# A change to a kernel

A Trainium2 kernel in Tile for eight cores. Each change is traced through the code before it is run; then its result is given, and at the end why.

## The inputs

From the reference program:

~~~python
kernel_name = 'mk_decoder_postln_d1_seqx_r4_f30bfd'
~~~

The reference program's inputs, by name, type and shape, before any split over the cores:

~~~text
x: bfloat16 [4, 512, 256]
ctx_1024: bfloat16 [4, 64, 256]
L0_attn_w_q: bfloat16 [256, 256]
L0_attn_w_k: bfloat16 [256, 256]
L0_attn_w_v: bfloat16 [256, 256]
L0_attn_w_o: bfloat16 [256, 256]
L0_xattn_wq: bfloat16 [256, 256]
L0_xattn_bq: bfloat16 [256]
L0_xattn_wk: bfloat16 [256, 256]
L0_xattn_bk: bfloat16 [256]
L0_xattn_wv: bfloat16 [256, 256]
L0_xattn_bv: bfloat16 [256]
L0_xattn_wo: bfloat16 [256, 256]
L0_xattn_bo: bfloat16 [256]
L0_ffn_router_w: bfloat16 [8, 256]
L0_ffn_w1: bfloat16 [8, 1024, 256]
L0_ffn_w2: bfloat16 [8, 256, 1024]
~~~

## The kernel

This version passes the check below.

~~~python
import concourse.bass as bass
import concourse.tile as tile
from concourse import mybir
from concourse.libnrt import PhysicalAddress, fabric_of
from concourse.masks import make_identity
BF = mybir.dt.bfloat16
F32 = mybir.dt.float32
I32 = mybir.dt.int32
ALU = mybir.AluOpType
ACT = mybir.ActivationFunctionType
AX = mybir.AxisListType
ET = mybir.EngineType
EIGHT = ("core_a", "core_b", "hbm")
FOUR = ("core_a", "core_b")
def input_shard_spec():
    return {
        "x": (FOUR, None, None),
        "ctx_1024": (FOUR, None, None),
        "L0_ffn_w1": (EIGHT, None, None),
        "L0_ffn_w2": (EIGHT, None, None),
    }
def kernel(tc, ins, outs):
    nc = tc.nc
    out = outs[0]
    x, ctx = ins["x"], ins["ctx_1024"]
    half = nc.sync.partition_id() % 2
    V, A, G, PE = nc.vector, nc.scalar, nc.gpsimd, nc.tensor
    ALONE = 4
    with tc.tile_pool(name="w", bufs=1) as W, tc.tile_pool(name="s", bufs=2) as S, tc.tile_pool(name="e", bufs=12) as E, \
            tc.tile_pool(name="h", bufs=6) as H, tc.tile_pool(name="p", bufs=1, space=bass.MemoryType.PSUM) as P:
        def psS():
            return P.tile([128, 1024], F32, name="ps_s", tag="s", bufs=2)
        def psM(dt=F32):
            return P.tile([128, 512 if dt == F32 else 1024], dt, name="ps_m", tag="m", bufs=2)
        def psO(dt=F32):
            return P.tile([128, 512 if dt == F32 else 1024], dt, name="ps_o", tag="o", bufs=1)
        def psA():
            return P.tile([128, 512], F32, name="ps_a", tag="a", bufs=1)
        def psL(dt=F32):
            return P.tile([128, 1024 if dt == F32 else 2048], dt, name="ps_l", tag="s", bufs=2)
        xin = W.tile([128, 4, 256], BF, name="xin")
        xown = W.tile([128, 2, 256], BF, name="xown")
        sw = W.tile([128, 4, 2, 256], BF, name="sw")
        xw = W.tile([128, 4, 2, 256], BF, name="xw")
        w1n = W.tile([128, 8, 256], BF, name="w1n")
        w2n = W.tile([128, 2, 1024], BF, name="w2n")
        ctxn = W.tile([64, 256], BF, name="ctxn")
        rwn = W.tile([8, 256], BF, name="rwn")
        bqk = W.tile([128, 2, 2], BF, name="bqk")
        bv = W.tile([1, 256], BF, name="bv")
        bo = W.tile([1, 256], BF, name="bo")
        def ldw(eng, dst, i, n):
            eng.dma_start(out=dst[:, i], in_=ins[n].rearrange("(c p) d -> p c d", p=128))
        ldw(A, sw, 1, "L0_attn_w_k")
        ldw(A, sw, 0, "L0_attn_w_q")
        for i in range(2):
            nc.sync.dma_start(out=xin[:, 2 * i:2 * i + 2, :], in_=x[0, 256 * i:256 * i + 256, :].rearrange("(c p) d -> p c d", p=128))
        A.preload_act_table_set("natural_log_exp_and_others")
        A.dma_start(out=w1n[:], in_=ins["L0_ffn_w1"][0].rearrange("(c p) d -> p c d", p=128))
        nc.sync.dma_start(out=w2n[:], in_=ins["L0_ffn_w2"][0].rearrange("(c p) d -> p c d", p=128))
        ldw(nc.sync, sw, 2, "L0_attn_w_v")
        ldw(nc.sync, sw, 3, "L0_attn_w_o")
        nc.sync.dma_start(out=xown[:], in_=x[0, bass.ds(half * 256, 256), :].rearrange("(c p) d -> p c d", p=128))
        nc.sync.dma_start(out=ctxn[:], in_=ctx[0])
        for i, n in ((1, "k"), (2, "v"), (0, "q"), (3, "o")):
            nc.sync.dma_start(out=xw[:, i], in_=ins["L0_xattn_w" + n].rearrange("(c p) d -> p c d", p=128))
        for i, n in enumerate(("q", "k")):
            nc.sync.dma_start(out=bqk[:, i], in_=ins["L0_xattn_b" + n].rearrange("(c p) -> p c", p=128))
        nc.sync.dma_start(out=bv[:], in_=ins["L0_xattn_bv"].rearrange("(o d) -> o d", o=1))
        nc.sync.dma_start(out=bo[:], in_=ins["L0_xattn_bo"].rearrange("(o d) -> o d", o=1))
        nc.sync.dma_start(out=rwn[:], in_=ins["L0_ffn_router_w"][:, :])
        kc = W.tile([1, 6], I32, name="kc")
        for i, v in enumerate((1, 128, 2, 8, 4, 256)):
            V.memset(kc[:, i:i + 1], v)
        junk = W.tile([128, 512], BF, name="junk")
        V.memset(junk[:], 0.0)
        def warm(ps, n, lhsT, rhs):
            for _ in range(n):
                PE.matmul(ps, lhsT, rhs, start=True, stop=True)
        ident = W.tile([128, 128], BF, name="ident")
        make_identity(nc, ident[:])
        pi = W.tile([128, 1], I32, name="pi")
        G.iota(pi[:], pattern=[[0, 1]], base=0, channel_multiplier=1)
        cg = W.tile([128, 8], F32, name="cg")
        G.iota(cg[:], pattern=[[1, 8]], base=0, channel_multiplier=0, allow_small_or_imprecise_dtypes=True)
        pg = W.tile([128, 1], I32, name="pg")
        V.tensor_scalar(pg[:], pi[:], 4, None, op0=ALU.logical_shift_right)
        pgf = W.tile([128, 1], F32, name="pgf")
        V.tensor_copy(pgf[:], pg[:])
        rowm = W.tile([128, 8], F32, name="rowm")
        V.tensor_scalar(rowm[:], cg[:], pgf[:], None, op0=ALU.is_equal)
        par1 = W.tile([128, 1], I32, name="par1")
        V.tensor_scalar(par1[:], pg[:], 1, None, op0=ALU.bitwise_and)
        msk = W.tile([128, 2], F32, name="msk")
        V.tensor_copy(msk[:, 1:2], par1[:])
        V.tensor_scalar(msk[:, 0:1], par1[:], -1.0, 1.0, op0=ALU.mult, op1=ALU.add)
        shift = W.tile([128, 1], F32, name="shift")
        G.memset(shift[:], -76.0)
        nhalf = W.tile([128, 1], F32, name="nhalf")
        G.memset(nhalf[:], -0.5)
        epst = W.tile([128, 1], F32, name="epst")
        G.memset(epst[:], 1e-5)
        va = W.tile([128, 4, 16, 17], BF, name="va")
        G.memset(va[:, :, :, 16:17], 1.0)
        ones = W.tile([128, 128], BF, name="ones")
        G.memset(ones[:], 1.0)
        v2b = W.tile([128, 8, 2, 17], BF, name="v2b")
        G.memset(v2b[:], 0.0)
        G.memset(v2b[0:64, :, 0, 16:17], 1.0)
        G.memset(v2b[64:128, :, 1, 16:17], 1.0)
        ebase = W.tile([128, 8], F32, name="ebase")
        G.memset(ebase[:], 2.718281828459045)
        tri = W.tile([128, 128], F32, name="tri")
        G.iota(tri[:], pattern=[[1, 128]], base=0, channel_multiplier=-1, allow_small_or_imprecise_dtypes=True)
        ups = W.tile([128, 128], BF, name="ups")
        G.tensor_scalar(ups[:], tri[:], 0.0, None, op0=ALU.is_gt)
        iof = W.tile([128, 128], F32, name="iof")
        G.iota(iof[:], pattern=[[1, 128]], base=1, channel_multiplier=0, allow_small_or_imprecise_dtypes=True)
        io1 = W.tile([128, 128], BF, name="io1")
        G.tensor_copy(io1[:], iof[:])
        NY = 3
        ySs = [W.tile([128, 4, 128], BF, name=f"yS{i}") for i in range(NY)]
        for i in range(NY):
            G.memset(ySs[i][:], 0.0)
        xT = W.tile([128, 2, 512], BF, name="xT")
        swT = W.tile([128, 4, 2, 256], BF, name="swT")
        kT = W.tile([128, 2, 2, 512], BF, name="kT")
        qs = W.tile([128, 2, 256], BF, name="qs")
        qz = W.tile([128, 2, 4, 256], BF, name="qz")
        V.memset(qz[:, 0].rearrange("p a b -> p (a b)"), 0.0)
        G.memset(qz[:, 1].rearrange("p a b -> p (a b)"), 0.0)
        rec = W.tile([128, 4, 16], F32, name="rec")
        ctxT = W.tile([128, 2, 64], BF, name="ctxT")
        rwT = W.tile([128, 2, 8], BF, name="rwT")
        k2T = W.tile([128, 2, 64], BF, name="k2T")
        k2b = W.tile([128, 2, 8, 64], BF, name="k2b")
        bqf = W.tile([128, 2, 2], F32, name="bqf")
        x2 = W.tile([128, 2, 256], BF, name="x2")
        Pm = W.tile([128, 2, 8, 128], BF, name="Pm")
        ws = W.tile([128, 2, 8], F32, name="ws")
        GT = W.tile([128, 2, 8, 128], BF, name="GT")
        xg = W.tile([128, 8, 4, 128], BF, name="xg")
        wown = [W.tile([128, 2048], BF, name=f"wown{i}") for i in range(2)]
        wall = [W.tile([128, 8, 2048], BF, name=f"wall{i}") for i in range(2)]
        res = W.tile([128, 2, 256], BF, name="res")
        rall = [W.tile([128, 8, 256], BF, name=f"rall{t}") for t in range(2)]
        def transposes(ps, srcs, w=128):
            for i, s in enumerate(srcs):
                p = s.shape[0]
                PE.transpose(ps[:s.shape[1], i * w:i * w + p], s, ident[:p, :p])
        def swtr(i, copy):
            ps = psM(BF)
            transposes(ps, [sw[:, i, t, c * 128:(c + 1) * 128] for c in range(2) for t in range(2)])
            copy(swT[:, i].rearrange("p c d -> p (c d)"), ps[:, 0:512])
        def xtr(i, copy):
            ps = psL(BF)
            transposes(ps, [xin[:, 2 * i + t, c * 128:(c + 1) * 128] for c in range(2) for t in range(2)])
            copy(xT[:, :, i * 256:i * 256 + 256], ps[:, 0:512].rearrange("p (c q) -> p c q", c=2))
        pqs = {}
        def qproj(c):
            pqs[c] = pq = psO()
            for k in range(2):
                PE.matmul(pq[:, 0:256], swT[:, 0, k, c * 128:(c + 1) * 128], xT[:, k, bass.ds(qoff, 256)], start=k == 0, stop=k == 1)
            if c == 0:
                for j in range(2):
                    r = slice(32 * j, 32 * j + 32)
                    V.tensor_copy(qz[r, c, j, 0:128], pq[r, 0:128])
            V.tensor_copy(qs[:, c, :], pq[:, 0:256])
            for j in (2, 3) if c == 0 else range(4):
                r = slice(32 * j, 32 * j + 32)
                V.tensor_copy(qz[r, c, j, :], qs[r, c, :])
        def kproj(c):
            pk = psM()
            for k in range(2):
                PE.matmul(pk[:], swT[:, 1, k, c * 128:(c + 1) * 128], xT[:, k, :], start=k == 0, stop=k == 1)
            for par in range(2):
                if c:
                    V.tensor_scalar(kT[:, c, par, :], pk[:], msk[:, par:par + 1], None, op0=ALU.mult)
                else:
                    A.activation(kT[:, c, par, :], pk[:], ACT.Copy, scale=msk[:, par:par + 1])
        def qrest():
            for j in range(2):
                r = slice(32 * j, 32 * j + 32)
                V.tensor_copy(qz[r, 0, j, 128:256], qs[r, 0, 128:256])
        es = {}
        pos_ = {}
        def scores(i):
            t, c, par, jj = i >> 3, (i >> 2) & 1, (i >> 1) & 1, i & 1
            ps = psS()
            for kt in range(4):
                PE.matmul(ps[:, kt * 256:kt * 256 + 256].rearrange("p (j q) -> p j q", j=2), kT[:, c, par, kt * 128:(kt + 1) * 128],
                          qz[:, c, 2 * jj:2 * jj + 2, t * 128:(t + 1) * 128], start=True, stop=True)
            e = E.tile([128, 4, 2, 128], BF, name="e")
            A.activation(e[:].rearrange("p a b c -> p (a b c)"), ps[:], ACT.Exp, scale=0.25, bias=shift[:])
            es[i] = e
        def norm(po, a, t, kind, h0, n):
            v = po.rearrange("p (h d) -> p h d", d=17)
            r = rec[:, kind * 2 + t, h0:h0 + n]
            V.reciprocal(r, v[:, :, 16])
            V.tensor_tensor(a.rearrange("p (h d) -> p h d", d=16), v[:, :, 0:16], r.unsqueeze(2).to_broadcast([128, n, 16]), op=ALU.mult)
        at = [S.tile([128, 256], BF, name="at") for _ in range(2)]
        aT = [S.tile([128, 2, 128], BF, name="aT") for _ in range(2)]
        def av(i):
            t, c, par, jj = i >> 3, (i >> 2) & 1, (i >> 1) & 1, i & 1
            if i % 4 == 0:
                pos_[t, c] = psA()
            po = pos_[t, c]
            for j2 in range(2):
                h = 4 * jj + 2 * j2 + par
                for kt in range(4):
                    PE.matmul(po[:, h * 17:h * 17 + 17], es[i][:, kt, j2, :], va[:, kt, c * 8 + h, :], start=kt == 0, stop=kt == 3)
            if i % 4 == 3:
                norm(po[:, 0:136], at[t][:, c * 128:(c + 1) * 128], t, 0, c * 8, 8)
        def avT(t, c):
            pt = psO(BF)
            transposes(pt, [at[t][:, c * 128:(c + 1) * 128]])
            V.tensor_copy(aT[t][:, c, :], pt[:, 0:128])
        def ln(src, dst, on_act):
            for _ in ln_parts(src, dst, on_act):
                pass
        def ln_parts(src, dst, on_act, act_applies=False):
            st = S.tile([128, 6], F32, name="ln_st")
            V.bn_stats(st[:], src)
            mv = S.tile([128, 2], F32, name="ln_mv")
            V.bn_aggr(mv[:], st[:])
            rs = S.tile([128, 1], F32, name="ln_rs")
            if on_act:
                A.activation(rs[:], mv[:, 1:2], ACT.Ln, bias=epst[:])
                A.activation(rs[:], rs[:], ACT.Exp, scale=-0.5)
            else:
                V.tensor_scalar(rs[:], mv[:, 1:2], 1e-5, None, op0=ALU.add)
                G.tensor_tensor(rs[:], rs[:], nhalf[:], op=ALU.pow)
            yield
            if act_applies:
                nb = S.tile([128, 1], F32, name="ln_nb")
                V.tensor_scalar(nb[:], mv[:, 0:1], rs[:], -1.0, op0=ALU.mult, op1=ALU.mult)
                A.activation(dst, src, ACT.Identity, scale=rs[:], bias=nb[:])
            else:
                V.tensor_scalar(dst, src, mv[:, 0:1], rs[:], op0=ALU.subtract, op1=ALU.mult)
        def gates(t, pe):
            zs = S.tile([128, 1], F32, name="zs")
            wr = S.tile([128, 8], BF, name="wr")
            V.tensor_reduce(zs[:], pe[:], axis=AX.X, op=ALU.add)
            V.reciprocal(zs[:], zs[:])
            V.tensor_scalar(wr[:], pe[:], zs[:], None, op0=ALU.mult)
            yield
            pw = psO() if t else psM()
            for e in range(8):
                PE.matmul(pw[:, e:e + 1], Pm[:, t, e, :], wr[:, e:e + 1], start=True, stop=True)
            if t == 0 and om:
                pf = pw[0:1, 8:9]
                PE.matmul(pf, om.pop()[:], ones[:, 0:1], start=True, stop=True)
                V.tensor_scalar(bad[:], pf, 127.5, None, op0=ALU.is_lt)
            V.tensor_copy(ws[:, t, :], pw[:, 0:8])
            yield
            for g in range(0, 8, 4 if t else 8):
                es = range(g, g + (4 if t else 8))
                pt = psO(BF) if t else psL(BF)
                transposes(pt, [Pm[:, t, e, :] for e in es])
                (V.tensor_copy if t else A.copy)(GT[:, t, g:es[-1] + 1].rearrange("p a b -> p (a b)"), pt[:, 0:len(es) * 128])
                yield
        def chain(t, slow=False):
            pool = psL if t else psM
            late = psO if t else psM
            ps = pool()
            PE.matmul(ps[:, 0:256], ident[:], xown[:, t, :], start=True, stop=False)
            for k in range(2):
                PE.matmul(ps[:, 0:256], aT[t][:, k, :], swT[:, 3, k, :], start=False, stop=k == 1)
            x1 = S.tile([128, 256], BF, name="x1")
            seen[t] = aT[t][:, 1, :]
            ln(ps[:, 0:256], x1[:], slow or t == 1)
            yield
            pt = pool(BF)
            transposes(pt, [x1[:, 0:128], x1[:, 128:256]])
            x1T = S.tile([128, 2, 128], BF, name="x1T")
            V.tensor_copy(x1T[:].rearrange("p a b -> p (a b)"), pt[:, 0:256])
            seen[t] = x1[:, 0:128]
            yield
            pq = pool()
            for c in range(2):
                for k in range(2):
                    PE.matmul(pq[:, c * 128:c * 128 + 128], xw[:, 0, k, c * 128:(c + 1) * 128], x1T[:, k, :], start=k == 0, stop=k == 1)
            q2T = S.tile([128, 2, 128], BF, name="q2T")
            e2 = S.tile([128, 8, 128], BF, name="e2")
            e2s[t] = e2
            seen[t] = x1T[:, 1, :]
            for c in range(2):
                V.tensor_scalar(q2T[:, c, :], pq[:, c * 128:c * 128 + 128], bqf[:, 0, c:c + 1], None, op0=ALU.add)
            yield
            for c in range(2):
                px = pool()
                if slow:
                    PE.matmul(px[:, 0:512], q2T[:, c, :], k2b[:, c].rearrange("p a b -> p (a b)"), start=True, stop=True)
                    pxv = px[:, 0:512].rearrange("p (h k) -> p h k", h=8)
                    mx = S.tile([128, 8], F32, name="mx")
                    V.tensor_reduce(mx[:], pxv, axis=AX.X, op=ALU.max)
                    d = S.tile([128, 8, 64], F32, name="d", bufs=1)
                    V.tensor_tensor(d[:], pxv, mx[:].unsqueeze(2).to_broadcast([128, 8, 64]), op=ALU.subtract)
                    ex = S.tile([128, 512], BF, name="ex", bufs=1)
                    A.activation(ex[:], d[:].rearrange("p a b -> p (a b)"), ACT.Exp, scale=0.25)
                    px = psO(BF)
                    transposes(px, [ex[:, j * 128:(j + 1) * 128] for j in range(4)])
                    V.tensor_copy(e2[:, c * 4:c * 4 + 4, :].rearrange("p a b -> p (a b)"), px[:, 0:512])
                    continue
                for j in range(4):
                    PE.matmul(px[:, j * 128:j * 128 + 128], k2b[:, c, 2 * j:2 * j + 2, :].rearrange("p a b -> p (a b)"), q2T[:, c, :], start=True, stop=True)
                A.activation(e2[:, c * 4:c * 4 + 4, :].rearrange("p a b -> p (a b)"), px[:, 0:512], ACT.Exp, scale=0.25)
            yield
            po = late()
            for cj in range(8):
                PE.matmul(po[:, cj * 34:cj * 34 + 34], e2[:, cj, :], v2b[:, cj].rearrange("p a b -> p (a b)"), start=True, stop=True)
            seen[t] = e2[:, 7, :]
            a2 = S.tile([128, 256], BF, name="a2")
            norm(po[:, 0:272], a2[:], t, 1, 0, 16)
            yield
            pt = late(BF)
            transposes(pt, [a2[:, 0:128], a2[:, 128:256]])
            a2T = S.tile([128, 2, 128], BF, name="a2T")
            V.tensor_copy(a2T[:].rearrange("p a b -> p (a b)"), pt[:, 0:256])
            seen[t] = a2[:, 0:128]
            yield
            ps = late()
            PE.matmul(ps[:, 0:256], ident[:], x1[:], start=True, stop=False)
            PE.matmul(ps[:, 0:256], ones[0:1, :], bo[:], start=False, stop=False)
            for k in range(2):
                PE.matmul(ps[:, 0:256], a2T[:, k, :], xw[:, 3, k, :], start=False, stop=k == 1)
            seen[t] = a2T[:, 1, :]
            yield from ln_parts(ps[:, 0:256], x2[:, t, :], slow)
            yield
            pt = late(BF)
            transposes(pt, [x2[:, t, 0:128], x2[:, t, 128:256]])
            x2T = S.tile([128, 2, 128], BF, name="x2T")
            V.tensor_copy(x2T[:].rearrange("p a b -> p (a b)"), pt[:, 0:256])
            seen[t] = x2[:, t, 0:128]
            yield
            pr = late()
            for k in range(2):
                PE.matmul(pr[:, 0:8], x2T[:, k, :], rwT[:, k, :], start=k == 0, stop=k == 1)
            seen[t] = x2T[:, 1, :]
            lg = S.tile([128, 8], F32, name="lg")
            V.tensor_copy(lg[:], pr[:, 0:8])
            m8 = S.tile([128, 8], F32, name="m8")
            V.max(m8[:], lg[:])
            cnt = S.tile([128, 8], BF, name="cnt")
            V.tensor_scalar(cnt[:], lg[:], m8[:, 1:2], None, op0=ALU.is_ge)
            pe = S.tile([128, 8], F32, name="pe")
            V.tensor_scalar(pe[:], lg[:], m8[:, 0:1], None, op0=ALU.subtract)
            if slow or t == 0:
                A.activation(pe[:], pe[:], ACT.Exp)
                pes[t] = pe
            else:
                G.tensor_tensor(pe[:], ebase[:], pe[:], op=ALU.pow)
            yield
            pc = late()
            PE.matmul(pc[:, 0:8], ups[:], cnt[:], start=True, stop=True)
            PE.matmul(pc[:, 8:16], ones[:], cnt[:], start=True, stop=True)
            if t:
                V.tensor_tensor(nreg[1][:], pc[0:1, 8:16], c0[:], op=ALU.max)
            else:
                V.tensor_scalar(nreg[0][:], pc[0:1, 8:8 + ALONE], 1.0, None, op0=ALU.max)
                V.tensor_scalar(c0[:, ALONE:], pc[0:1, 8 + ALONE:16], 1.0, None, op0=ALU.max)
            pos = S.tile([128, 8], F32, name="pos")
            V.scalar_tensor_tensor(pos[:], pc[:, 0:8], 1.0, cnt[:], op0=ALU.add, op1=ALU.mult)
            place = lambda e: V.tensor_scalar(Pm[:, t, e, :], io1[:], pos[:, e:e + 1], None, op0=ALU.is_equal)
            order = [*range(ALONE, 8), *range(ALONE)] if t else range(8)
            for e in order[:2]:
                place(e)
            yield
            shapes(t)
            yield
            gate[t] = gates(t, pe)
            ahead = 5 if t == 0 else 0
            for e in order[2:2 + ahead]:
                place(e)
            if ahead:
                yield
            for i, e in enumerate(order):
                if i + 2 + ahead < 8:
                    place(order[i + 2 + ahead])
                pd = psM()
                for k in range(2):
                    w = 128 if e < ALONE else 256
                    PE.matmul(pd[:, k * w:k * w + 128], x2[:, t, k * 128:(k + 1) * 128], Pm[:, t, e, :], start=k == 0, stop=True, skip_group_check=True)
                src = pd[:, 0:2 * w].rearrange("p (k s) -> p k s", k=2)[:, :, 0:128]
                if e < ALONE:
                    dst = xg[:, e, 2 * t:2 * t + 2, :]
                    if t:
                        dst, src = dst.shape_from_register(DR[e]), src.shape_from_register(DR[e])
                else:
                    dst = xg[:, e].rearrange("p (k t) s -> p k t s", k=2)[:, :, t]
                    if t:
                        dst, src = dst.shape_from_register(DR[e]), src.shape_from_register(DR[e])
                (V.tensor_copy if t else A.copy)(dst, src)
                yield
        gate, SR, DR, e2s, pes, seen, hots = {}, {}, {}, {}, {}, {}, []
        zb = W.tile([128, 1], F32, name="zb")
        zj = W.tile([128, 1], F32, name="zj")
        def shapes(t):
            why = "a tile has 128 tokens"
            for et, eng in ((ET.DVE, V), (ET.PE, PE), (ET.Activation, A)):
                one, big, two, eight, four, wide = KC[et]
                _, ns = nc.values_load_multi_w_load_instructions(nreg[t][:], engines=[et], min_val=0, max_val=128, skip_runtime_bounds_check_because=why)
                def regs(first, es, dim):
                    r = [eng.shape_register(first + i) for i in range(len(es))]
                    for g in range(0, len(es), 4):
                        eng.move_shape(r[g:g + 4], [[(one, ns[e]), dim, (one, one), (one, one)] for e in es[g:g + 4]])
                    return dict(zip(es, r))
                alone = {ET.DVE: (big, two), ET.PE: (one, one), ET.Activation: (big, eight)}[et]
                both = {ET.DVE: (big, four), ET.PE: (big, two), ET.Activation: (big, eight)}[et]
                SR[et, t] = regs(4 * t, range(ALONE), alone)
                if t:
                    if et == ET.DVE:
                        DR.update(SR[et, t])
                        DR.update(regs(12, range(ALONE, 8), (wide, two)))
                    SR[et, 2] = regs(8, range(ALONE, 8), both)
        KC = {}
        def consts():
            for et in (ET.PE, ET.Activation, ET.DVE):
                KC[et] = nc.values_load_multi_w_load_instructions(kc[0:1, :], engines=[et], min_val=1, max_val=256, skip_runtime_bounds_check_because="constants")[1]
        c0 = W.tile([1, 8], F32, name="c0")
        G.memset(c0[:], 1.0)
        nreg = [W.tile([1, n], I32, name=f"nreg{n}") for n in (ALONE, 8)]
        def flipw(j, src):
            ps = psO(BF)
            transposes(ps, src)
            V.tensor_copy(wown[j // 2][:, j % 2 * 1024:(j % 2 + 1) * 1024], ps[:])
        def xprep():
            ps = psM(BF)
            for c in range(2):
                PE.transpose(ps[:, c * 64:c * 64 + 64], ctxn[:, c * 128:(c + 1) * 128], ident[0:64, 0:64])
                PE.transpose(ps[:, 128 + c * 8:136 + c * 8], rwn[:, c * 128:(c + 1) * 128], ident[0:8, 0:8])
            V.tensor_copy(ctxT[:].rearrange("p a b -> p (a b)"), ps[:, 0:128])
            V.tensor_copy(rwT[:].rearrange("p a b -> p (a b)"), ps[:, 128:144])
            G.tensor_copy(bqf[:], bqk[:])
            yield
            ps = psM()
            for c in range(2):
                for k in range(2):
                    PE.matmul(ps[:, c * 64:c * 64 + 64], xw[:, 1, k, c * 128:(c + 1) * 128], ctxT[:, k, :], start=k == 0, stop=k == 1)
                V.tensor_scalar(k2T[:, c, :], ps[:, c * 64:c * 64 + 64], bqf[:, 1, c:c + 1], None, op0=ALU.add)
                G.tensor_tensor(k2b[:, c], k2T[:, c, :].unsqueeze(1).to_broadcast([128, 8, 64]), rowm[:].unsqueeze(2).to_broadcast([128, 8, 64]), op=ALU.mult)
            yield
            ps = psM()
            for r in range(2):
                o = ps[r * 64:r * 64 + 64, 0:256]
                for k in range(2):
                    PE.matmul(o, ctxT[:, k, :], xw[:, 2, k, :], start=k == 0, stop=False)
                PE.matmul(o, ones[0:1, 0:64], bv[:], start=False, stop=True)
                pv = o.rearrange("p (s r d) -> p s r d", s=8, r=2)
                V.tensor_copy(v2b[r * 64:r * 64 + 64, :, r, 0:16], pv[:, :, r, :])
            yield
        def vprep():
            swtr(2, V.tensor_copy)
            yield
            for g in range(2):
                ps = psM()
                for i in range(2):
                    kt = 2 * g + i
                    for k in range(2):
                        PE.matmul(ps[:, i * 256:i * 256 + 256], xT[:, k, kt * 128:(kt + 1) * 128], swT[:, 2, k, :], start=k == 0, stop=k == 1)
                V.tensor_copy(va[:, 2 * g:2 * g + 2, :, 0:16], ps[:].rearrange("p (t h d) -> p t h d", t=2, d=16))
                yield
        def bcast(i):
            with tc.collective(replica_groups=[list(range(8))], shared_outs=[wall[i][:]], sems=1, stream=f"w{i}") as cc:
                (recv,) = cc.sems
                inc = cc.remote_dma_broadcast_einops(wall[i][:], wown[i][:], remote_sem=recv, repeat="R p f -> S p R f")
                cc.wait_inc(recv, inc, acquire=[wall[i][:]])
        step = lambda g, n=1: [next(g, None) for _ in range(n)]
        w1s = [[w1n[:, t, j * 128:(j + 1) * 128] for t in range(8)] for j in range(2)]
        w2s = [[w2n[:, c, h * 128:(h + 1) * 128] for h in range(j * 4, j * 4 + 4) for c in range(2)] for j in range(2)]
        vp, xp, ch = vprep(), xprep(), [chain(0), chain(1)]
        def hot(n, cols=128):
            if not hots:
                hots.append(psA())
            warm(hots[0][:, 0:cols], n, seen[1], junk[:, 0:cols])
        w1T = wall[0][:].rearrange("p e (k h) -> p e k h", k=2)
        w2T = wall[1][:].rearrange("p e (h d) -> p e h d", h=8)
        hts, yvs, acc, om = {}, {}, [], []
        bad = W.tile([1, 1], I32, name="bad")
        def check_sums():
            ok = S.tile([128, 64], F32, name="ok")
            rv = rec[:].rearrange("p a b -> p (a b)")
            V.tensor_scalar(ok[:], rv, 1e-36, None, op0=ALU.is_ge)
            V.scalar_tensor_tensor(ok[:], rv, 1e33, ok[:], op0=ALU.is_le, op1=ALU.mult)
            om = S.tile([128, 1], BF, name="om")
            V.tensor_reduce(om[:], ok[:], axis=AX.X, op=ALU.min)
            return om
        def zero():
            V.scalar_tensor_tensor(zb[:], e2s[1][:, 7, 0:1], 0.0, pes[0][:, 0:1], op0=ALU.mult, op1=ALU.mult)
            A.activation(zj[:], zb[:], ACT.Gelu)
        def up(u):
            t, e = u
            rp, ra = SR[ET.PE, t][e], SR[ET.Activation, t][e]
            for hq in range(2 if t == 2 else 1):
                ph = psS()
                if t == 2:
                    phv = ph[:].rearrange("p (i t s) -> p i t s", i=4, t=2)
                    rhs = [xg[:, e, 2 * k:2 * k + 2, :] for k in range(2)]
                else:
                    phv = ph[:].rearrange("p (i s) -> p i s", i=8)
                    rhs = [xg[:, e, 2 * t + k, :] for k in range(2)]
                for i in range(phv.shape[1]):
                    hc = hq * 4 + i
                    for k in range(2):
                        PE.matmul(phv[:, i].shape_from_register(rp), w1T[:, e, k, hc * 128:hc * 128 + 128], rhs[k].shape_from_register(rp), start=k == 0, stop=k == 1)
                hT = H.tile([128, 8, 128], BF, name="hT")
                A.activation(hT[:].shape_from_register(ra), ph[:].rearrange("p (a s) -> p a s", s=128).shape_from_register(ra), ACT.Gelu, bias=zb[:])
                hts[u, hq] = hT
                yield
        def down(u):
            t, e = u
            rp, rv = SR[ET.PE, t][e], SR[ET.DVE, t][e]
            n = 4 if t == 2 else 2
            py = psM()[:, 0:n * 128].rearrange("p (a s) -> p a s", s=128)
            pyv = py.rearrange("p (c t) s -> p c t s", c=2) if t == 2 else py
            for hq in range(n // 2):
                for i in range(16 // n):
                    hc = hq * 4 + i
                    hT = hts[u, hq][:, 2 * i:2 * i + 2, :] if t == 2 else hts[u, hq][:, i, :]
                    for c in range(2):
                        PE.matmul(pyv[:, c].shape_from_register(rp), w2T[:, e, hc, c * 128:c * 128 + 128], hT.shape_from_register(rp),
                                  start=(hc == 0 and c == 0), stop=hc == 7, skip_group_check=True)
                if hq == n // 2 - 1:
                    yS = ySs[seq.index(u) % NY][:, 0:n, :]
                    V.tensor_copy(yS.shape_from_register(rv), py.shape_from_register(rv))
                yield
        def flip(u):
            t, e = u
            pt = (psO if t else psM)(BF)
            yS = ySs[seq.index(u) % NY]
            ts = range(2) if t == 2 else (t,)
            transposes(pt, [yS[:, c * len(ts) + i, :] for i in range(len(ts)) for c in range(2)])
            yv = S.tile([128, 2, 256], BF, name="yv", bufs=4)
            for i, tt in enumerate(ts):
                V.tensor_scalar(yv[:, i, :], pt[:, i * 256:i * 256 + 256], ws[:, tt, e:e + 1], None, op0=ALU.mult)
            yvs[u] = yv
        def resid(t):
            if t == 0:
                acc.append(psA())
            PE.matmul(acc[-1][:, t * 256:t * 256 + 256], ident[:], x2[:, t, :], start=t == 0, stop=False, skip_group_check=True)
        def comb(u):
            t, e = u
            for i, tt in enumerate(range(2) if t == 2 else (t,)):
                PE.matmul(acc[-1][:, tt * 256:tt * 256 + 256], GT[:, tt, e, :], yvs[u][:, i, :], start=False, stop=u == seq[-1], skip_group_check=True)
        seq = [(0, e) for e in range(ALONE)] + [(2, e) for e in range(ALONE, 8)] + [(1, e) for e in range(ALONE)]
        ch0 = lambda n=1: step(ch[0], n)
        ch1 = lambda n=1: step(ch[1], n)
        with tc.manual_schedule(engines={ET.PE}):
            qoff = (nc.tensor.partition_id() % 2) * 256
            consts()
            warm(psS()[:, 0:512], 3, junk[:, 0:128], junk[:])
            swtr(1, V.tensor_copy)
            xtr(0, A.copy)
            xtr(1, V.tensor_copy)
            swtr(0, V.tensor_copy)
            qproj(0)
            kproj(0)
            scores(0)
            scores(1)
            kproj(1)
            qproj(1)
        qrest()
        for i in range(16):
            if i + 2 < 16:
                scores(i + 2)
            if i in (0, 1, 4, 5):
                f = i if i < 2 else i - 2
                flipw(f, (w1s + w2s)[f])
                if f % 2:
                    bcast(f // 2)
            if i in (1, 2):
                step(vp, i)
            if i == 7:
                swtr(3, V.tensor_copy)
            if i in (8, 9, 10):
                step(xp)
            for k in {3: (0, 1), 14: (12, 13), 15: (14, 15)}.get(i, (i - 2,) if i >= 4 else ()):
                av(k)
                if k % 4 == 3:
                    avT(k >> 3, (k >> 2) & 1)
            if i in (9, 11, 12, 13, 14):
                ch0()
        ch1()
        ch0()
        hot(9, 256)
        ch1()
        ch0(2)
        hot(5)
        ch1()
        hot(8)
        ch1()
        ch0()
        seen[1] = e2s[1][:, 3, :]
        hot(6)
        ch1()
        ch0()
        zero()
        upg = [up(u) for u in seq]
        N = len(seq)
        def U(i):
            step(upg[i])
        with tc.manual_schedule(engines={ET.PE, ET.DVE}):
            ch0()
            hot(7)
            ch0()
            hot(2)
            ch1()
            ch0(2)
            ch0()
            hot(6)
            ch1()
            U(0)
            ch0(2)
            step(gate[0])
            om.append(check_sums())
            U(1)
            hot(14)
            ch1()
            ch1()
            step(down(seq[0]))
            ch1()
            step(gate[0], 2)
            ch1()
            flip(seq[0])
            ch0()
            hot(3)
            ch1()
            ch1()
            U(2)
            ch1()
            ch0()
            step(down(seq[1]))
            ch1()
            U(3)
            flip(seq[1])
            ch1()
            ch0()
            step(down(seq[2]))
            resid(0)
            comb(seq[0])
            ch1()
            ch0()
            flip(seq[2])
            U(4)
            ch1()
            comb(seq[1])
            U(4)
            ch1()
            step(gate[1])
            step(down(seq[3]))
            ch1()
            fin = ln_parts(acc[-1][:, 0:256], res[:, 0, :], False, True)
            for i in range(4, N + 2):
                dn = down(seq[i]) if i < N else iter(())
                un = upg[i + 1] if i + 1 < N else iter(())
                step(un)
                step(dn)
                if i == 4:
                    step(gate[1])
                if i == 6:
                    resid(1)
                if i - 1 < N:
                    flip(seq[i - 1])
                if i == 4:
                    step(gate[1])
                if i in (10, 11):
                    step(fin)
                step(un)
                step(dn)
                if i < 10:
                    comb(seq[i - 2])
                elif i > 10:
                    if i == 11:
                        comb(seq[8])
                    comb(seq[i - 2])
                if i == 4:
                    step(gate[1])
            ln(acc[-1][:, 256:512], res[:, 1, :], False)
        def slow_attention(t):
            for c in range(2):
                po = psA()
                for h in range(8):
                    ps = psS()
                    PE.matmul(ps[:, 0:512], qz[:, c, h >> 1, t * 128:(t + 1) * 128], kT[:, c, h & 1, :], start=True, stop=True)
                    nm = S.tile([128, 1], F32, name="nm")
                    V.tensor_reduce(nm[:], ps[:, 0:512], axis=AX.X, op=ALU.max)
                    V.tensor_scalar(nm[:], nm[:], -0.25, None, op0=ALU.mult)
                    ex = S.tile([128, 512], BF, name="ex", bufs=1)
                    A.activation(ex[:], ps[:, 0:512], ACT.Exp, scale=0.25, bias=nm[:])
                    pt = psM(BF)
                    transposes(pt, [ex[:, kt * 128:(kt + 1) * 128] for kt in range(4)])
                    eT = S.tile([128, 512], BF, name="eT", bufs=1)
                    V.tensor_copy(eT[:], pt[:, 0:512])
                    for kt in range(4):
                        PE.matmul(po[:, h * 17:h * 17 + 17], eT[:, kt * 128:(kt + 1) * 128], va[:, kt, c * 8 + h, :], start=kt == 0, stop=kt == 3)
                norm(po[:, 0:136], at[t][:, c * 128:(c + 1) * 128], t, 0, c * 8, 8)
                avT(t, c)
        def slow_path():
            for t in range(2):
                slow_attention(t)
                step(chain(t, True), 40)
                step(gate[t], 5)
            resid(0)
            resid(1)
            for u in seq:
                step(up(u), 3)
                step(down(u), 3)
                flip(u)
                comb(u)
            for t in range(2):
                ln(acc[-1][:, t * 256:t * 256 + 256], res[:, t, :], True)
        DISP = (ET.PE, ET.Activation, ET.DVE)
        regs = {et: nc.values_load_multi_w_load_instructions(bad[0:1, 0:1], engines=[et], min_val=0, max_val=1, skip_runtime_bounds_check_because="a flag")[1][0] for et in DISP}
        for arm in tc.Switch(regs, 2):
            if arm == 1:
                slow_path()
        of = out.rearrange("b s d -> (b s) d").rearrange("(r t p) d -> p r t d", r=8, t=2)
        fabric = fabric_of("TRN2")
        def route(src, dst):
            return fabric.reachable_engines(src.rid, src.se_id, dst.rid, dst.se_id)
        with tc.collective(replica_groups=[list(range(8))], shared_outs=[r[:] for r in rall], sems=2, stream="out") as cc:
            for arm in tc.SwitchCoreId([ET.Pool, ET.SP], n=128):
                chip = [PhysicalAddress.from_rid_pnc(arm.pa.rid, p) for p in range(8)]
                root = next(p for p in chip if p.to_logical() % 8 == 0)
                rank = arm.logical % 8
                if rank:
                    for t in range(2):
                        cc.remote_dma(rall[t][:, rank, :], res[:, t, :], remote_sem=cc.sems[t], dma_engine_mask=route(arm.pa, root), pid=root.pnc, routing_id=root.rid)
                else:
                    cc.wait_entry_barrier(synchronizes=[r[:] for r in rall])
                    nc.sync.dma_start(out=of[:, 0, :, :], in_=res[:])
                    got = sum(route(p, root).bit_count() for p in chip if p.to_logical() % 8)
                    for t in range(2):
                        cc.wait_inc(cc.sems[t], got, acquire=[rall[t][:]])
                        nc.sync.dma_start(out=of[:, 1:8, t, :], in_=rall[t][:, 1:8, :])
~~~

## The check

Each version is built for the chip and then run in the instruction-level simulator with its race detector on. The run must end, and the outputs must be finite and agree with the reference within bounds. A version can fail by a data race, a semaphore race, a deadlock, NaN or inf, wrong values, a read of memory that it has not written, or a refusal by the build. The simulator fills memory that was never written with NaN and refuses most reads of bytes that still belong to an earlier tile. Tile gives a tile its slot at its first write; tiles of one tag take their slots in the order in which the code first writes them, while other ready work may be reordered; a deadlock over slots is found when the kernel is built.

## Change 1, to the kernel above

~~~diff
--- before.py
+++ after.py
@@ -535,7 +535,7 @@
                 V.tensor_scalar(yv[:, i, :], pt[:, i * 256:i * 256 + 256], ws[:, tt, e:e + 1], None, op0=ALU.mult)
             yvs[u] = yv
         def resid(t):
-            if t == 0:
+            if not acc:
                 acc.append(psA())
             PE.matmul(acc[-1][:, t * 256:t * 256 + 256], ident[:], x2[:, t, :], start=t == 0, stop=False, skip_group_check=True)
         def comb(u):
@@ -580,105 +580,9 @@
                     avT(k >> 3, (k >> 2) & 1)
             if i in (9, 11, 12, 13, 14):
                 ch0()
-        ch1()
-        ch0()
-        hot(9, 256)
-        ch1()
-        ch0(2)
-        hot(5)
-        ch1()
-        hot(8)
-        ch1()
-        ch0()
-        seen[1] = e2s[1][:, 3, :]
-        hot(6)
-        ch1()
-        ch0()
-        zero()
-        upg = [up(u) for u in seq]
-        N = len(seq)
-        def U(i):
-            step(upg[i])
-        with tc.manual_schedule(engines={ET.PE, ET.DVE}):
-            ch0()
-            hot(7)
-            ch0()
-            hot(2)
-            ch1()
-            ch0(2)
-            ch0()
-            hot(6)
-            ch1()
-            U(0)
-            ch0(2)
-            step(gate[0])
-            om.append(check_sums())
-            U(1)
-            hot(14)
-            ch1()
-            ch1()
-            step(down(seq[0]))
-            ch1()
-            step(gate[0], 2)
-            ch1()
-            flip(seq[0])
-            ch0()
-            hot(3)
-            ch1()
-            ch1()
-            U(2)
-            ch1()
-            ch0()
-            step(down(seq[1]))
-            ch1()
-            U(3)
-            flip(seq[1])
-            ch1()
-            ch0()
-            step(down(seq[2]))
-            resid(0)
-            comb(seq[0])
-            ch1()
-            ch0()
-            flip(seq[2])
-            U(4)
-            ch1()
-            comb(seq[1])
-            U(4)
-            ch1()
-            step(gate[1])
-            step(down(seq[3]))
-            ch1()
-            fin = ln_parts(acc[-1][:, 0:256], res[:, 0, :], False, True)
-            for i in range(4, N + 2):
-                dn = down(seq[i]) if i < N else iter(())
-                un = upg[i + 1] if i + 1 < N else iter(())
-                step(un)
-                step(dn)
-                if i == 4:
-                    step(gate[1])
-                if i == 6:
-                    resid(1)
-                if i - 1 < N:
-                    flip(seq[i - 1])
-                if i == 4:
-                    step(gate[1])
-                if i in (10, 11):
-                    step(fin)
-                step(un)
-                step(dn)
-                if i < 10:
-                    comb(seq[i - 2])
-                elif i > 10:
-                    if i == 11:
-                        comb(seq[8])
-                    comb(seq[i - 2])
-                if i == 4:
-                    step(gate[1])
-            ln(acc[-1][:, 256:512], res[:, 1, :], False)
         def slow_attention(t):
             for c in range(2):
-                po = psA()
+                po = acc[0]
                 for h in range(8):
                     ps = psS()
                     PE.matmul(ps[:, 0:512], qz[:, c, h >> 1, t * 128:(t + 1) * 128], kT[:, c, h & 1, :], start=True, stop=True)
@@ -709,11 +613,106 @@
                 comb(u)
             for t in range(2):
                 ln(acc[-1][:, t * 256:t * 256 + 256], res[:, t, :], True)
-        DISP = (ET.PE, ET.Activation, ET.DVE)
-        regs = {et: nc.values_load_multi_w_load_instructions(bad[0:1, 0:1], engines=[et], min_val=0, max_val=1, skip_runtime_bounds_check_because="a flag")[1][0] for et in DISP}
-        for arm in tc.Switch(regs, 2):
+        ch1()
+        ch0()
+        hot(9, 256)
+        ch1()
+        ch0(2)
+        hot(5)
+        ch1()
+        hot(8)
+        ch1()
+        ch0()
+        seen[1] = e2s[1][:, 3, :]
+        hot(6)
+        ch1()
+        ch0()
+        zero()
+        upg = [up(u) for u in seq]
+        N = len(seq)
+        def U(i):
+            step(upg[i])
+        with tc.manual_schedule(engines={ET.PE, ET.DVE}):
+            ch0()
+            hot(7)
+            ch0()
+            hot(2)
+            ch1()
+            ch0(2)
+            ch0()
+            hot(6)
+            ch1()
+            U(0)
+            ch0(2)
+            step(gate[0])
+            om.append(check_sums())
+            U(1)
+            hot(14)
+            ch1()
+            ch1()
+            step(down(seq[0]))
+            ch1()
+            step(gate[0], 2)
+            ch1()
+            flip(seq[0])
+            ch0()
+            hot(3)
+            ch1()
+            flag = {et: nc.values_load_multi_w_load_instructions(bad[0:1, 0:1], engines=[et], min_val=0, max_val=1, skip_runtime_bounds_check_because="a flag")[1][0]
+                    for et in (ET.PE, ET.Activation, ET.DVE, ET.Pool)}
+            ch1()
+            U(2)
+            ch1()
+            ch0()
+            step(down(seq[1]))
+            ch1()
+            U(3)
+            flip(seq[1])
+            ch1()
+            ch0()
+            step(down(seq[2]))
+            resid(0)
+            comb(seq[0])
+            ch1()
+            ch0()
+            flip(seq[2])
+            U(4)
+            ch1()
+            comb(seq[1])
+            U(4)
+            ch1()
+            step(gate[1])
+            step(down(seq[3]))
+            ch1()
+            fin = ln_parts(acc[-1][:, 0:256], res[:, 0, :], False, True)
+            for i in range(4, N):
+                dn = down(seq[i])
+                un = upg[i + 1] if i + 1 < N else iter(())
+                if i in (10, 11):
+                    step(fin)
+                step(un)
+                step(dn)
+                if i == 4:
+                    step(gate[1])
+                if i == 6:
+                    resid(1)
+                flip(seq[i - 1])
+                if i == 4:
+                    step(gate[1])
+                step(un)
+                step(dn)
+                if i < 10:
+                    comb(seq[i - 2])
+                if i == 4:
+                    step(gate[1])
+        for arm in tc.Switch(flag, 2):
             if arm == 1:
                 slow_path()
+                continue
+            flip(seq[N - 1])
+            for u in seq[8:]:
+                comb(u)
+            ln(acc[-1][:, 256:512], res[:, 1, :], False)
         of = out.rearrange("b s d -> (b s) d").rearrange("(r t p) d -> p r t d", r=8, t=2)
         fabric = fabric_of("TRN2")
         def route(src, dst):
~~~

### Trace

1. The diff by hunk.
 - `resid`: `if t == 0:` becomes `if not acc:`; PSUM tag "a" (one slot).
 - The main body (warm-ups through the tail `ln`) moves below `slow_path`.
 - `slow_attention`: `po = psA()` becomes `po = acc[0]`.
 - `flag` replaces `regs`, is loaded early inside `manual_schedule`, and gains `ET.Pool`.
 - The loop becomes `range(4, N)`; `fin` moves to the top of a trip.
 - `flip(seq[N - 1])`, `comb` of `seq[8:]` and the tail `ln` move into arm 0; arm 1 runs `slow_path()` then `continue`.

2. Moved definitions. `slow_attention` and `slow_path` are closures and are called only from arm 1. By then `gate`, `seq`, `acc` and `upg` exist, so no name is read before it is bound. `continue` only advances the iterator of `tc.Switch`, so the arm body ends there.

3. Who writes `bad` before the flag load? `gates(0)` writes it in its second segment, under `if t == 0 and om`. The order is `step(gate[0])`, `om.append(check_sums())`, later `step(gate[0], 2)`, then `flip`, `hot(3)`, `ch1()`, and then `flag`. `bad` is written two calls' worth of work earlier, as a [1,1] I32 tile, and the load reads `bad[0:1, 0:1]`. PE and DVE are in manual order here: the PE load waits on the DVE compare, which needs `pf` and `om`, both earlier on their engines. No later PE instruction is needed, hence no cycle. `bad` has no second writer, because `om.pop()` leaves `om` empty and the slow `gates(0)` skips that branch.

4. Do the engines of the Switch cover its arms? Arm 0: `flip` uses PE and V, `comb` uses PE, and `ln(..., False)` uses V plus `G.tensor_tensor(... op=ALU.pow)` on SBUF operands, so Pool is required and is in `flag`. Arm 1: `chain(t, True)` takes the `slow` branches, with `ln(..., slow or t == 1)` and `if slow or t == 0: A.activation`, so it uses PE, Activation and DVE. `shapes` loads on the same three. Nothing needs SP. GpSimd touches only `rs` and `nhalf`, never PSUM, which the Trainium skill's PSUM page forbids it.

5. Loop by hand, N = 12.
 - i=4: `down(seq[4])` is a pair unit with two segments; `un = upg[5]`; `flip(seq[3])`; `gate[1]` gets three steps, four with the earlier one, matching its four yields; `comb(seq[2])`.
 - i=7: `un = upg[8]`, one segment; `flip(seq[6])`; `comb(seq[5])`.
 - i=9: `flip(seq[8])`, `comb(seq[7])`.
 - i=10: `fin` first segment, `down(seq[10])`, `flip(seq[9])`.
 - i=11: `fin` second segment, `down(seq[11])`, `flip(seq[10])`.
 Arm 0 then flips `seq[11]` and combines 8, 9, 10, 11. Every unit is flipped once and combined once.

6. Is `fin` now too early? It reads `acc[-1][:, 0:256]`, token tile 0, to which units `seq[0..7]` contribute. `comb(seq[7])` is emitted at i=9, before `fin` at i=10, and `seq[8:]` are all t=1 and write columns 256:512. The values are complete.

7. Bank conflict: `acc` is 512 fp32, one 2 KiB bank. ScalarE reads its left half in the `Identity` of `fin` at i=11, and arm 0's `comb(seq[8])` writes its right half. The skill states that disjoint columns of one bank still collide. The read comes first in program order on the same tile, and Tile orders any same-bank pair of two engines within a tensor, so the matmul waits for it.

8. Accumulation bits. `resid(0)` has `start=True` and clears the bank's bits; `resid(1)` at i=6 has `start=False`, so columns 256:512, not yet written, are overwritten and their bits set. No other matmul with `start` touches that bank before arm 0: `hots[0]` held the single "a" slot earlier and its last use, `hot(3)`, precedes `resid(0)`. The combines in arm 0 therefore add correctly. Reads of the left half without a `stop` match how `comb` sets `stop` only for `seq[-1]`.

9. Slots of tag "a". Arm 0 still uses `acc`, so a new `psA()` in arm 1 would ask for the one slot while `acc` might be held by the Switch. Both edits remove that request: `po = acc[0]` and `if not acc`. In `slow_attention`, `po[:, 0:136]` fits 512 columns, each head starts its own group with `start=kt == 0`, and `norm` reads before the next c writes. Then `resid(0)` clears the bank again, so arm 1 starts its sums afresh.

10. Slots of tag "yv", bufs=4. Entering the Switch, units 8, 9, 10 hold three; the fourth, last used by `seq[7]`, was freed by its `comb` at i=9. Arm 0 gives it to `seq[11]`. Could arm 1 starve if 8 to 10 stay held until the Switch ends? `slow_path` does `flip(u)` then `comb(u)` per unit, so one slot suffices. How the builder releases across arms is not printed, but even the strict case fits.

11. Other tiles in the arms. `ySs[11 % 3]` is `ySs[2]`, written by `down(seq[11])`; its previous holder `seq[8]` was flipped at i=9, before `down(seq[11])`. `flip(seq[11])` takes a `psM` slot: `py` of `seq[11]` is released by its DVE copy and `pt` of `seq[10]` by its scaling. `GT`, `ws` and `x2` are in pool W and arm 0 only reads them. `hts` entries were consumed before the Switch. The tail `ln` takes "ln_st", "ln_mv" and "ln_rs" slots; the second segment of `fin` ended at i=11, freeing its own.

12. Overwritten dictionaries: `slow_path` replaces `yvs[u]` and `SR`, which would hurt arm 0 if arm 1 were traced first. The loop over two values takes arm 0 before arm 1 in the natural order; the generator itself is not printed.

13. Output: `res[:, 0, :]` is written by `fin` before the Switch, and `res[:, 1, :]` in arm 0. Arm 1 rewrites both. The collective after the Switch reads `res` through tracked tiles, so it waits for both halves.

14. Weighing. No printed line shows a fault. The riskiest new access is the use of outside tiles (`acc`, three `yv`) in one arm while the other arm allocates. It is closed by `po = acc[0]`, `if not acc` and the one-at-a-time `flip`/`comb` of `slow_path`. A slot deadlock at the build is the residual doubt. The forecast is a pass.

Verdict before the run: it passes the check (chance of passing: 77 in 100).

### Result

The version passed the check.

## Why change 1 passed

A near version deadlocked:

~~~text
concourse.bass_interp.DeadlockException: Deadlock detected!
Tile ps_a_1757 (needed by I-1772, InstMatmult from kernel.py::599) is waiting for a slot of tag 'a' of pool 'p' (bufs=1); all of that tag's slots are held by ps_a_1281.
Tile eT_1788 (needed by I-1789, InstTensorCopy from kernel.py::597) is waiting for a slot of tag 'eT' (without tag= or offset=, a tile's tag is its name) of pool 's' (bufs=1); all of that tag's slots are held by eT_1770.
Tile ps_m_1819 (needed by I-1820, InstMatmult from kernel.py::150) is waiting for a slot of tag 'm' of pool 'p' (bufs=2); all of that tag's slots are held by ps_m_1783, ps_m_1801.
[cut]
~~~

From that version to this one:

~~~diff
--- before.py
+++ after.py
@@ -536,5 +536,5 @@
             yvs[u] = yv
         def resid(t):
-            if t == 0:
+            if not acc:
                 acc.append(psA())
             PE.matmul(acc[-1][:, t * 256:t * 256 + 256], ident[:], x2[:, t, :], start=t == 0, stop=False, skip_group_check=True)
@@ -583,5 +583,5 @@
         def slow_attention(t):
             for c in range(2):
-                po = psA()
+                po = acc[0]
                 for h in range(8):
                     ps = psS()
~~~

The easiest place to break is tag "a" of pool "p", which has a single slot (`bufs=1`). Change 1 moves the last uses of the accumulator, `comb(u)` for `seq[8:]` and the tail `ln(acc[-1][:, 256:512], ...)`, into arm 0. In the passing kernel these stood before the Switch, so the accumulator was finished there and `psA()` inside `slow_path` could take the slot.

The near version keeps `po = psA()` and `if t == 0:`. Its message shows the result: `ps_a_1757`, needed by matmul I-1772, waits for a slot of tag 'a' held by `ps_a_1281`. `ps_a_1281` is likely the accumulator and `ps_a_1757` the first `po`. The waits on `eT` and `ps_m` follow from it, since the blocked matmul reads an `eT` tile.

This version asks for no new tile there. `po = acc[0]` writes the slow attention sums into the tile already held, and `if not acc` stops `resid(0)` from requesting another. The reuse is sound: `norm` takes the values out, and `resid(0)` then restarts the bank with `start=True`.

The rule comes from the message: a tile waits while all slots of its tag are held. That an outside tile used in one arm stays held in the other is likely, not printed.

On a chip. No chip run of this version is shown, and a pass in the simulator leaves that open.

The trace in hindsight. The forecast was right. Step 9 decided it: one "a" slot, and both edits remove the request. Step 11 is false in "`flip(seq[11])` takes a `psM` slot": `seq[11]` is `(1, 3)`, so `(psO if t else psM)` gives `psO`, tag "o" with one slot; `pt` of `seq[10]` has the same tag, and its scaling frees it. Step 3 is false in "two calls' worth of work earlier": after `step(gate[0], 2)` five calls stand before `flag`, namely `ch1`, `flip`, `ch0`, `hot(3)`, `ch1`. Its conclusion holds. Step 11 is also false for `x2`: only `chain`, `resid` and the slow path use it, so arm 0 does not read it. Step 12 is false for `SR`: only `up` and `down` look units up in it, and arm 0 calls neither, so only the replaced `yvs` could hurt arm 0. Steps 9, 10 and 12 rested on unseen builder behaviour: slots held across arms, and arm order. The pass settles the slot doubts; arm 0 first is likely.

To carry over. When the last uses of a tile move into one arm of a Switch, check whether the other arm requests a new tile of the same single-slot tag, directly or through a helper, instead of writing into the tile already held.
